# A change to a kernel

A Trainium2 kernel in raw Bass. Each change is traced through the code before it is run; then its result is given, and at the end why.

## The inputs

The reference program's inputs, by name, type and shape:

~~~text
x: float32 [1250, 1024]
src: int32 [41250]
dst: int32 [41250]
edge_weight: float32 [41250]
L0_gnn_bias: float32 [1024]
L0_mix_W_qkv: float32 [1024, 3072]
L0_mix_qn_w: float32 [1024]
L0_mix_kn_w: float32 [1024]
L0_mix_W_out: float32 [1024, 1024]
L0_mix_b_out: float32 [1024]
L0_ffn_norm_scale: float32 [1024]
L0_ffn_gate_w: float32 [1024, 8]
L0_ffn_gate_b: float32 [8]
L0_ffn_mlp1_w: float32 [8, 1024, 512]
L0_ffn_mlp1_b: float32 [8, 512]
L0_ffn_mlp2_w: float32 [8, 256, 1024]
L0_ffn_mlp2_b: float32 [8, 1024]
~~~

## The kernel

This version passes the check below. Parts that the changes do not touch are left out, as marked.

~~~python
from contextlib import ExitStack
import concourse.bass as bass
from concourse import mybir
F32 = mybir.dt.float32
F16 = mybir.dt.float16
I32 = mybir.dt.int32
U32 = mybir.dt.uint32
ALU = mybir.AluOpType
ACT = mybir.ActivationFunctionType
AX = mybir.AxisListType
ENG = mybir.EngineType
P = 128
N, D = 1250, 1024
TT = 125
NT = N // TT
KT = D // P
# ... lines 17 to 19 left out
E, HID = 8, 256
# ... lines 21 to 29 left out
STEPS = (GROUPS + 2) * G
# ... lines 31 to 43 left out
BLOCKS = (2 * N + E * (P - 1)) // P
SX = 32.0
SW = 256.0
ST = 16.0
# ... lines 48 to 52 left out
A_AT = 40000
# ... lines 54 to 57 left out
def build_gps_layer(nc, x, edges, gnn_bias, w_qkv, qn_w, kn_w, w_flat, b_out,
# ... lines 59 to 63 left out
    with ExitStack() as ctx:
        arena = ctx.enter_context(nc.sbuf_tensor("arena", [P, TOP // 4], F32))
        bank = [ctx.enter_context(nc.psum_tensor(f"bank{b}", [P, 512], F32)) for b in range(6)]
        windows = ctx.enter_context(nc.psum_tensor("windows", [P, G * P], F32))
        bank += [windows[:, 0:512], windows[:, 512:1024]]
        sem = lambda name: ctx.enter_context(nc.semaphore(name))
# ... lines 70 to 84 left out
        class Place:
            def __init__(self, at, end):
                self.at, self.end = at, end
            def __call__(self, shape, dt=F32):
                n = 2 if dt == F16 else 4
                for s in shape:
                    n *= s
                v = view(self.at, shape, dt)
                self.at += -(-n // 32) * 32
                assert self.at <= self.end, (self.at, self.end)
                return v
        S = Place(S_AT, TOP)
        ident = S([P])
        ones = S([P])
        upper = S([P])
# ... lines 100 to 140 left out
        w_first = C([3]); w_last = C([3]); ends_i = C([3, 2], I32); n_win = C([3]); first = C([3])
        past = C([3]); shift = C([3])
        pick = C([3, STEPS], F16)
        step_iota = C([STEPS])
        win_pick = C([3, STEPS], F16)
        win_f = C([STEPS])
        wsc = C([STEPS])
        B = Place(B_AT, C_AT)
        part = [B([2, HALF], F16) for _ in range(2)]
        wide = [view(one_hot_at, [PIECE]), view(stage_at, [PIECE]), view(B_AT, [PIECE]), view(xs_late_at, [PIECE])]
        knw = B([D])
        kw = B([512])
        kt_ = [B([D], F16) for _ in range(2)]
        vt_ = [B([PAIRS, 130], F16) for _ in range(2)]
        junk = B([512], F16)
        xs = [B([D]) for _ in range(2)] + xs_late
        B.at = B_AT + 2 * PIECE * 4
        acc_lo_part += [B([8 * P], F16) for _ in range(2)]
        wo = view(B_AT, [2, KT, D], F16)
        acc_hi_part = view(table_at, [WINDOWS // 8, 8 * P], F16)
        T = Place(table_at, TOP)
        xm = [T([D]) for _ in range(2)]
        tm = [T([D]) for _ in range(2)]
        xn2 = T([D])
        tt = T([KT, TT])
        logits = T([NT, E]); top_v = T([NT, E]); top_i = T([NT, E], U32)
        quarter.append(T([QUARTER]))
        quarter_part.append(T([2, QUARTER], F16))
        after_quarter = T.at
        bias_b = T([D]); scale_b = T([D])
        gate_f = T([KT * E])
        gate_bias = T([E])
        Q = Place(stage_at, after_quarter)
        usq = [Q([GW]) for _ in range(2)]
        qss = Q([3, GW])
        wg = view(C_AT, [2, KT, D], F16)
        slot_off = [B_AT, XNT_AT, A_AT + 40000]
        eslot = [(view(o, [2, KT * 512], F16), view(o + 16384, [2, 2 * D], F16)) for o in slot_off]
        arena16 = arena[:, :].bitcast(F16)
        C = Place(C_AT, S_AT)
        bias = C([3 * BIAS])
        T = C
        hb = T([2 * HID]); glu = T([HID]); lin = T([HID]); sg = T([HID]); act = T([HID])
        actT = T([2, 2, P], F16)
        blk_i = T([BLOCKS], I32); bias_i = T([BLOCKS], I32); exp_i = T([BLOCKS], I32); base_i = T([E + 1], I32)
        T2 = Place(table_at, TOP)
        rows = [T2([D]) for _ in range(2)]
        row_idx = [T2([1], I32) for _ in range(2)]
# ... lines 189 to 208 stand in the diff
        xt_psum = sem("xt_psum"); xt_hi = sem("xt_hi"); xt_done = sem("xt_done")
        wide_in = [sem(f"wide_in{b}") for b in range(4)]
        wkv_hi = sem("wkv_hi"); wkv_lo = sem("wkv_lo")
        stage_in = [sem(f"stage_in{h}") for h in range(2)]
# ... lines 213 to 223 left out
        qk_ready = sem("qk_ready"); q_sq = sem("q_sq"); m_mm = sem("m_mm"); m_hi = sem("m_hi"); m_done = sem("m_done")
# ... lines 225 to 232 left out
        xb_ready = sem("xb_ready"); mix_mm = sem("mix_mm"); x1_half = sem("x1_half")
        xn2_ready = sem("xn2_ready"); base_ready = sem("base_ready")
        base_out = [sem(f"base_out{h}") for h in range(2)]
        sd2_ready = sem("sd2_ready"); stat2_ready = sem("stat2_ready")
        t_ready = sem("t_ready")
# ... lines 238 to 244 stand in the diff
        row_in = [sem(f"row_in{h}") for h in range(2)]; idx_ready = sem("idx_ready")
        rt_psum = sem("rt_psum"); rt_hi = sem("rt_hi"); rt_done = sem("rt_done")
        h_mm = sem("h_mm"); h_evac = sem("h_evac"); glu_ready = sem("glu_ready"); sg_ready = sem("sg_ready")
        act_ready = sem("act_ready"); at_psum = sem("at_psum"); a_hi = sem("a_hi"); a_done = sem("a_done")
        y_mm = sem("y_mm"); y_ready = sem("y_ready")
        y_scaled = sem("y_scaled"); y_added = sem("y_added"); to_ready = sem("to_ready")
        probs_ready = sem("probs_ready"); prob_mm = sem("prob_mm"); p_ready = sem("p_ready")
# ... lines 252 to 254 left out
        START = 1
        class Steps:
            def __init__(self, eng, s):
                self.eng, self.s, self.base, self.n = eng, s, 0, 0
            def done(self, ins):
                self.n += 1
                ins.then_inc(self.s, 1)
                self.eng.wait_ge(self.s, self.base + self.n)
            def enter(self, i, per):
                self.start = self.base + self.n if not hasattr(self, "start") else self.start
                self.base, self.n, self.per = self.start + i * per, 0, per
            def leave(self, iters):
                assert self.n == self.per, (self.n, self.per)
                self.base, self.n = self.start + iters * self.per, 0
# ... lines 269 to 271 left out
        def tok(i, n=TT):
            return bass.ds(i * TT, n)
# ... lines 274 to 291 left out
        Q_AT = {}
        for u in range(11):
            if u in (1, 3, 5, 7, 9, 10):
                Q_AT[u, "mid"] = KV_GROUPS + len(Q_AT)
# ... lines 296 to 301 stand in the diff
            for a, b in ((0, 112), (112, TT)):
                eng.dma_start(to[a:b], frm[a:b]).then_inc(s, 16)
        def row_of(rows3, i):
            return rows3[bass.ds(i, 1)].rearrange("o p d -> (o p) d")
# ... lines 306 to 320 left out
        def _(sp):
# ... lines 322 to 325 left out
            def load_wkv(m):
# ... lines 327 to 329 left out
                sp.dma_start(wide_part(m), kv_rows[:, 4 * below:4 * below + 4, D + q * 512:D + (q + 1) * 512]).then_inc(wide_in[m % 4], 16)
# ... lines 331 to 356 left out
            def load_wq(t, h):
                if t > 0:
                    sp.wait_ge(q_mm, 6 * t + 3 * h - 3)
                for hl in range(2):
                    sp.dma_start(wq[h][:, hl].rearrange("p k c -> p (k c)"), split_dram[hl, t, :, h * D:(h + 1) * D]).then_inc(wq_in[h], 16)
            def load_wo(hl):
                for m in range(N_PIECE_O):
                    sp.dma_start(wo[:, hl, 2 * m:2 * m + 2, :], split_dram[hl, N_PIECE_Q + m].rearrange("p (k c) -> p k c", c=D)).then_inc(wo_in[hl], 16)
            def load_wg():
                for half in range(2):
                    for hl in range(2):
                        sp.dma_start(wg[:, hl, :, half * 512:half * 512 + 512],
                                     wg_dram[hl].rearrange("(k p c) -> p k c", p=P, c=D)[:, :, half * 512:half * 512 + 512]).then_inc(wg_in[half], 16)
# ... lines 370 to 406 left out
            sp.dma_start(gate_f, gate_w).then_inc(mixc_in, 16)
            sp.dma_start(gate_bias, gate_b.partition_broadcast(P)).then_inc(mixc_in, 16)
# ... lines 409 to 449 left out
            def load_bias(e, s):
                at = e % 3 * BIAS
                sp.dma_start(bias[:, at:at + 2 * HID], mlp1_b[e * 2 * HID:(e + 1) * 2 * HID].partition_broadcast(P)).then_inc(s, 16)
                sp.dma_start(bias[:, at + 2 * HID:at + BIAS], mlp2_b[e * D:(e + 1) * D].partition_broadcast(P)).then_inc(s, 16)
            sp.wait_ge(mix_mm, 2 * NT)
# ... lines 455 to 462 left out
            sp.wait_ge(spare_in, 16)
            for h in range(2):
                sp.wait_ge(quarter_out[h], 16 * QUARTERS)
            sp.sem_inc(t_whole, 1)
# ... lines 467 to 472 stand in the diff
                sp.sem_inc(expert_ready, 1)
            sp.wait_ge(count_in, 1)
            for e in range(3, E):
                done = sp.value_load(base_i[0:1, e - 2:e - 1], min_val=1, max_val=BLOCKS)
                sp.wait_ge(y_ready, START + done)
# ... lines 478 to 483 left out
        def _(pool):
            st = Steps(pool, pool_step)
            for s in (at_done,):
                pool.sem_inc(s, START)
            st.done(pool.memset(ident, 0.0))
            pool.affine_select(out=ident, in_=ident, pattern=[[-1, P]], compare_op=ALU.not_equal, fill=1.0,
                               base=0, channel_multiplier=1).then_inc(consts, 1)
            pool.memset(ones, 1.0).then_inc(consts, 1)
            st.done(pool.memset(upper, 1.0))
            pool.affine_select(out=upper, in_=upper, pattern=[[1, P]], compare_op=ALU.is_gt, fill=0.0,
                               base=0, channel_multiplier=-1).then_inc(consts, 1)
            pool.iota(step_iota, [[1, STEPS]], base=0, channel_multiplier=0,
                      allow_small_or_imprecise_dtypes=True).then_inc(consts, 1)
            pool.iota(col_iota, [[1, P], [0, 2]], base=0, channel_multiplier=0,
                      allow_small_or_imprecise_dtypes=True).then_inc(consts, 1)
            pool.memset(zeros, 0.0).then_inc(consts, 1)
            for tile_, v in ((eps_x, EPS_LN / (SX * SX)), (eps_k, EPS_Q * 65536.0), (eps_den, 64e-12 * EPS_Q),
                             (eps_b, EPS_LN), (eps_t, EPS_T / (ST * ST))):
                pool.memset(tile_, v).then_inc(consts, 1)
# ... lines 503 to 505 left out
            pool.wait_ge(kv_used, START + NT)
# ... lines 507 to 511 left out
            def attend_lo(j, g, unit):
                pool.wait_ge(at_hi, unit + 1)
                pool.tensor_tensor(ut16[:, j, bass.ds(2 * g + 1, 1), :].rearrange("p o n -> p (o n)"), att[j % 2],
                                   ut16[:, j, bass.ds(2 * g, 1), :].rearrange("p o n -> p (o n)"), ALU.subtract).then_inc(at_done, 1)
# ... lines 516 to 518 left out
            pool.tensor_tensor(bias_b, bias_b, tm[1], ALU.add).then_inc(mixc_ready, 1)
            pool.wait_ge(mixc_ready, 1)
            def mix_in(i, h, t):
                pool.wait_ge(xm_in[h], 32 * (t + 1))
                pool.tensor_tensor(xm[h][0:TT], xm[h][0:TT], bias_b[0:TT], ALU.add).then_inc(xb_ready, 1)
            def mix_out(i, h):
                pool.wait_ge(t_ready, i + 1)
                pool.tensor_tensor(xm[h][0:TT], xm[h][0:TT], xn2[0:TT], ALU.add).then_inc(base_ready, 1)
# ... lines 527 to 536 left out
            for t in range(1, NT // 2 - 1):
                for h in range(2):
                    i = 2 * t + h
                    attend_lo(4 * h, t + 1, PAIRS * (t + 1) + 4 * h)
                    mix_out(i - 1, 1 - h)
# ... lines 542 to 554 stand in the diff
                for c, at in enumerate(([o // 2 for o in slot_off], [0, BIAS, 2 * BIAS])):
                    pool.memset(moves[:, c, e:e + 1], float(at[(e + 1) % 3] - at[e % 3])).then_inc(route_iota, 1)
            pool.wait_ge(tokens_ready, 1)
            pool.wait_ge(t_whole, 1)
            def gather(b, s):
                pool.tensor_copy(row_idx[s], tok_of[:, bass.ds(b, 1)]).then_inc(idx_ready, 1)
                pool.wait_ge(idx_ready, b + 1)
                apart(pool)
                pool.indirect_dma_start(out=rows[s], out_offset=None, in_=t_dram,
                                        in_offset=bass.IndirectOffsetOnAxis(ap=row_idx[s], axis=0)).then_inc(row_in[s], 16)
            def add_block(b, s):
                pool.tensor_copy(to_idx[s], to_of[:, bass.ds(b, 1)]).then_inc(to_ready, 1)
# ... lines 567 to 571 left out
                pool.indirect_dma_start(out=out, out_offset=bass.IndirectOffsetOnAxis(ap=to_idx[s], axis=0), in_=ysb[s], in_offset=None,
                                        compute_op=ALU.add).then_inc(y_added, 16)
# ... lines 574 to 590 left out
        def _(pe):
            for s in (kv_used, gate_mm):
                pe.sem_inc(s, START)
            pe.wait_ge(consts, 11)
            rows_of = [P, P, LAST_ROWS]
            def first_counts():
                pe.wait_ge(table_step, 1)
                for r in range(3):
                    for q in range(r):
                        pe.matmul(bank[7][:, r:r + 1], ones[0:rows_of[q], :], n_win[0:rows_of[q], q:q + 1], start=(q == 0), stop=False)
                    mm = pe.matmul(bank[7][:, r:r + 1], upper[0:rows_of[r], :], n_win[0:rows_of[r], r:r + 1], start=(r == 0), stop=True)
                mm.then_inc(table_mm, 1)
            def table_column(c, b):
                terms = ((dst8, src_hi), (lo_c,), (ew_hi, ew_lo), (None,))[c]
                for r in range(3):
                    n = rows_of[r]
                    for term in terms:
                        lhs, rhs = (ones16[0:n, :], win_pick) if c == 3 else (term[0:n, r, :], pick)
                        mm = pe.matmul(bank[b][:, 0:STEPS], lhs, rhs[0:n, r, :], start=(r == 0 and term is terms[0]), stop=(r == 2 and term is terms[-1]))
                mm.then_inc(table_mm, 1)
            def xt_half(i, half):
                o = bank[xt_bank(i, half)]
                for k in range(4):
                    mm = pe.transpose(o[:, k * TT:(k + 1) * TT], xs[i % 4][0:TT, (4 * half + k) * P:(4 * half + k + 1) * P], ident[0:TT, 0:TT])
                mm.then_inc(xt_psum, 1)
            def kv_unit(i, b, c0, lower=None):
                for k in range(KT):
# ... lines 618 to 621 left out
                    for n, (l, r) in enumerate(((0, 0), (0, 1), (1, 0))):
                        mm = pe.matmul(bank[b][0:TT, :], xt[:, l, k, tok(i)], wkv[:, r, k, c0:c0 + 512],
                                       start=(k == 0 and n == 0), stop=(k == KT - 1 and n == 2))
                mm.then_inc(kv_mm, 1)
            def kv_sums():
                for p in range(PAIRS):
                    for l, r in ((0, 0), (0, 1), (1, 0)):
                        mm = pe.matmul(bank[3 + p // 3][:, (p % 3) * 130:(p % 3) * 130 + 129], kt_[l][0:TT, p * P:(p + 1) * P],
                                       vt_[r][0:TT, p, 0:129], start=False, stop=False, skip_group_check=True)
                mm.then_inc(kv_used, 1)
            def step_slots(n):
                _, slot = nc.values_load_multi_w_load_instructions(
# ... lines 634 to 636 left out
            def steps(n, zero_with=None, slot=None):
# ... lines 638 to 647 left out
                for j in range(G):
# ... lines 649 to 651 left out
                    mm = pe.matmul(o, key_lo, lo, start=False, stop=False, skip_group_check=True)
# ... lines 653 to 717 left out
            def kv_turn():
                pe.wait_ge(kvn_ready, 1)
                for p in range(PAIRS):
                    mm = pe.transpose(bank[3 + p // 4][:, (p % 4) * P:(p % 4 + 1) * P], kvn[:, p, :], ident)
                mm.then_inc(kvt_psum, 1)
            def wo_fold(n):
# ... lines 724 to 730 left out
                for c, (l, r) in enumerate(((0, 0), (0, 1), (1, 0))):
                    mm = pe.matmul(bank[fold_bank(n)][:, :], kvt[:, l, k * P:(k + 1) * P], wo[:, r, k, half * 512:half * 512 + 512], start=(c == 0), stop=(c == 2))
# ... lines 733 to 743 left out
            def q_units(t, first=False, last=False):
                for u in range(6):
# ... lines 746 to 750 left out
                    for k in range(KT):
# ... lines 752 to 755 left out
                        for c, (l, r) in enumerate(((0, 0), (1, 0), (0, 1))):
                            mm = pe.matmul(bank[u % 3][:, 0:n], wq[h][:, l, k, :], xt[:, r, k, a:a + n],
                                           start=(k == 0 and c == 0), stop=(k == KT - 1 and c == 2))
                    mm.then_inc(q_mm, 1)
# ... lines 760 to 782 left out
            def attend_part(t, h, o, half, a, b):
                c0 = half * 512
                for k in range(a, b):
                    for c, (l, r) in enumerate(((0, 0), (0, 1), (1, 0))):
                        mm = pe.matmul(o[half][0:TT, :], ut16[:, k, bass.ds(2 * t + l, 1), h * TT:(h + 1) * TT].rearrange("p o n -> p (o n)"),
                                       wo[:, r, k, c0:c0 + 512], start=False, stop=(k == KT - 1 and c == 2))
                if b == KT:
                    mm.then_inc(mix_mm, 1)
            pe.wait_ge(acc_done, START + GROUPS)
            pe.wait_ge(wg_in[0], 32)
            pe.wait_ge(q_evac, START + 3 * KT)
# ... lines 794 to 800 left out
            pe.wait_ge(at_f, START + 4)
# ... lines 802 to 807 left out
            pe.wait_ge(at_done, START + PAIRS)
# ... lines 809 to 811 left out
            def mix_tile(i, h, t, attend=True):
# ... lines 813 to 817 left out
                if h == 0:
                    pe.wait_ge(at_done, START + PAIRS * (t + 1))
# ... lines 820 to 824 left out
            def gate_tile(i, h):
                pe.wait_ge(t_ready, i + 1)
                if not (isinstance(i, int) and i == 0):
                    pe.wait_ge(tt_done, 2 * i)
                for k in range(KT):
                    mm = pe.transpose(bank[4 + k // 4][:, (k % 4) * TT:(k % 4 + 1) * TT], tm[h][0:TT, k * P:(k + 1) * P], ident[0:TT, 0:TT])
# ... lines 831 to 852 stand in the diff
            mm.then_inc(token_mm, 1)
            pe.wait_ge(probs_ready, 1)
            for u in range(2 * NT):
                for c in range(2):
                    mm = pe.matmul(bank[1][:, 0:BLOCKS], place_hot[0:TT, u, :], block_p[0:TT, c, u, :], start=(u == 0 and c == 0), stop=(u == 2 * NT - 1 and c == 1))
            mm.then_inc(prob_mm, 1)
            def row_T(b, s, q):
                pe.wait_ge(row_in[s], 16 * (q + 1))
                for k in range(KT):
                    mm = pe.transpose(bank[2 + 2 * s + k // 4][:, (k % 4) * P:(k % 4 + 1) * P], rows[s][:, k * P:(k + 1) * P], ident)
                mm.then_inc(rt_psum, 1)
            def up(b, s, off, half):
# ... lines 865 to 867 left out
                for k in range(4 * half, 4 * half + 4):
                    for c, (l, r) in enumerate(((0, 0), (0, 1), (1, 0))):
                        mm = pe.matmul(bank[6][:, :], rowT[s][:, l, k, :], arena16[:, bass.ds(off + (r * KT + k) * 512, 512)],
                                       start=(k == 0 and c == 0), stop=(k == KT - 1 and c == 2))
                if half == 1:
                    mm.then_inc(h_mm, 1)
            def act_T(b):
                pe.wait_ge(act_ready, b + 1)
                for k in range(2):
                    mm = pe.transpose(bank[7][:, k * P:(k + 1) * P], act[:, k * P:(k + 1) * P], ident)
                mm.then_inc(at_psum, 1)
            def down(b):
                off = pe.value_load(blk_i[0:1, bass.ds(b, 1)], min_val=0, max_val=TOP // 2 - 12288)
                pe.wait_ge(a_done, b + 1)
                pe.wait_ge(y_ready, START + b)
                for half in range(2):
                    for k in range(2):
                        for c, (l, r) in enumerate(((0, 0), (0, 1), (1, 0))):
                            mm = pe.matmul(bank[half][:, :], actT[:, l, k, :], arena16[:, bass.ds(off + 8192 + r * 2048 + k * D + half * 512, 512)],
                                           start=(k == 0 and c == 0), stop=(k == 1 and c == 2))
                mm.then_inc(y_mm, 1)
            def expert_block(b, s, q, first=False, last=False):
                off = pe.value_load(blk_i[0:1, bass.ds(b, 1)], min_val=0, max_val=TOP // 2 - 12288)
                need = pe.value_load(exp_i[0:1, bass.ds(b, 1)], min_val=0, max_val=E)
# ... lines 892 to 911 left out
        def _(act_e):
            a_ = act_e
            st = Steps(a_, act_step)
            for s in (q_evac,):
                a_.sem_inc(s, START)
# ... lines 917 to 924 left out
            def row_sums(i):
# ... lines 926 to 929 left out
                a_.activation(st_[:, 1:2], st_[:, 0:1], ACT.Copy, scale=-1.0 / D).then_inc(row_mean, 1)
# ... lines 931 to 1187 left out
        def _(v):
# ... lines 1189 to 1214 left out
            def window_picks():
# ... lines 1216 to 1219 left out
                for r in range(3):
                    st.done(v.tensor_scalar(pick[:, r, :], step_iota, first[:, r:r + 1], None, ALU.is_ge))
                    st.done(v.scalar_tensor_tensor(pick[:, r, :], step_iota, past[:, r:r + 1], pick[:, r, :], ALU.is_lt, ALU.mult))
                    ins = v.scalar_tensor_tensor(win_pick[:, r, :], step_iota, shift[:, r:r + 1], pick[:, r, :], ALU.add, ALU.mult)
# ... lines 1224 to 1278 left out
            def accumulate(n):
                s = n % 2
                _, at = nc.values_load_multi_w_load_instructions(
# ... lines 1282 to 1396 left out
            def key_sums():
                v.wait_ge(kv_used, START + NT)
                for b in range(3):
                    n = min(3, PAIRS - 3 * b)
                    ins = v.tensor_scalar(ks_sum[:, 3 * b:3 * b + n], bank[3 + b][:, 0:390].rearrange("p (a b) -> p a b", b=130)[:, 0:n, P], 2.0 ** -12, 1e-30,
# ... lines 1402 to 1407 left out
                for b in range(3):
                    n = min(3, PAIRS - 3 * b)
                    for r0 in (0, 64):
                        ins = v.tensor_tensor(kvn[r0:r0 + 64, 3 * b:3 * b + n, r0:r0 + 64],
# ... lines 1412 to 1414 left out
            def kvt_lo():
                for b in range(2):
                    c = slice(4 * b * P, 4 * (b + 1) * P)
                    v.wait_ge(kvt_hi, b + 1)
                    ins = v.tensor_tensor(kvt[:, 1, c], bank[3 + b][:, :], kvt[:, 0, c], ALU.subtract)
                ins.then_inc(kvt_ready, 1)
            def fold_lo(n):
# ... lines 1422 to 1424 left out
                v.scalar_tensor_tensor(wo[:, 1, k, c], bank[fold_bank(n)][:, :], FOLD, wo[:, 0, k, c], ALU.mult, ALU.subtract).then_inc(m_done, 1)
            def acc_part_lo(k):
                v.wait_ge(acc_hi, k + 1)
                v.tensor_tensor(acc_lo_part[k], w_acc[:, k * D:(k + 1) * D], acc_hi_part[:, k, :], ALU.subtract).then_inc(acc_lo, 1)
            def q_unit(t, u):
# ... lines 1430 to 1432 left out
                v.wait_ge(q_split, START + 6 * t + u)
                v.tensor_tensor(qss[:, g, 0:n], qss[:, g, 0:n], usq[u % 2][:, 0:n], ALU.add).then_inc(q_split, 1)
            def attend_unit(j, g, unit):
# ... lines 1436 to 1440 left out
                if unit >= 2:
                    v.wait_ge(at_done, START + unit - 1)
                st.done(v.tensor_tensor(a, o[:, 0:AW], eps_row[:, cols], ALU.add))
# ... lines 1444 to 1470 left out
            def add_half(i, h, half):
# ... lines 1472 to 1474 left out
                v.wait_ge(mix_mm, 2 * i + half + 1)
                v.scalar_tensor_tensor(xm[h][0:TT, c], o[0:TT, :], 1.0 / (SX * SW), xm[h][0:TT, c], ALU.mult, ALU.add).then_inc(x1_half, 1)
            def mix_norm(i, t, h):
# ... lines 1478 to 1486 left out
                v.tensor_scalar(xn2[0:TT], xm[h][0:TT], ln_mv[0:TT, h, 0:1], ln_rs[0:TT, h, :], ALU.subtract, ALU.mult).then_inc(xn2_ready, 1)
                v.wait_ge(sd2_ready, 2 * i + 2)
                st.done(v.reciprocal(tiny[0:TT, 2:3], tiny[0:TT, 1:2]))
                v.wait_ge(t_out[h], 32 * t)
                v.wait_ge(xn2_ready, i + 1)
# ... lines 1492 to 1499 stand in the diff
            for j in range(2):
                attend_unit(j, 1, PAIRS + j)
            for half in range(2):
# ... lines 1503 to 1510 left out
            for i in range(2, NT - 2):
                t, h = divmod(i, 2)
                unit = PAIRS * (t + 1) + 4 * h
                qs = list(quarters(i))
                attend_unit(4 * h, t + 1, unit)
# ... lines 1516 to 1521 stand in the diff
                attend_unit(4 * h + 2, t + 1, unit + 2)
                quarter_split(qs[2])
                add_half(i, h, 0)
                attend_unit(4 * h + 3, t + 1, unit + 3)
                quarter_split(qs[3])
                add_half(i, h, 1)
                for q in qs[4:]:
                    quarter_split(q)
# ... lines 1530 to 1537 stand in the diff
                add_half(i, i % 2, 1)
                for q in quarters(i, 4):
# ... lines 1540 to 1608 stand in the diff
            st.done(v.tensor_tensor(prob[0:TT, 1, :], pe_[0:TT], prob[0:TT, 0, :], ALU.mult))
            st.done(v.tensor_copy(p_hl[0:TT, 0, :], flat(prob[0:TT])))
            st.done(v.tensor_tensor(p_hl[0:TT, 1, :], flat(prob[0:TT]), p_hl[0:TT, 0, :], ALU.subtract))
            for c in range(2):
                ins = v.tensor_tensor(block_p[0:TT, c], block_hot[0:TT], p_hl[0:TT, c, :].unsqueeze(2).to_broadcast([TT, 2 * NT, BLOCKS]), ALU.mult)
            ins.then_inc(probs_ready, 1)
            v.wait_ge(prob_mm, 1)
            st.done(v.tensor_copy(p_of, bank[1][:, 0:BLOCKS]))
            v.sem_inc(p_ready, 1)
            def row_lo(b, s):
                for q in range(2):
                    v.wait_ge(rt_hi, 2 * b + q + 1)
                    ins = v.tensor_tensor(rowT[s][:, 1, 4 * q:4 * q + 4, :], bank[2 + 2 * s + q][:, :].rearrange("p (k n) -> p k n", n=P),
                                          rowT[s][:, 0, 4 * q:4 * q + 4, :], ALU.subtract)
                ins.then_inc(rt_done, 1)
            def swiglu(b):
                at = v.value_load(bias_i[0:1, bass.ds(b, 1)], min_val=0, max_val=2 * BIAS)
                v.wait_ge(h_mm, b + 1)
                v.scalar_tensor_tensor(hb, bank[6][:, :], 1.0 / (ST * SW), bias[:, bass.ds(at, 2 * HID)], ALU.mult, ALU.add).then_inc(h_evac, 1)
# ... lines 1628 to 1631 left out
                st.done(v.scalar_tensor_tensor(lin, lin, 1.0, glu, ALU.add, ALU.mult))
# ... lines 1633 to 1635 left out
            def act_lo(b):
                v.wait_ge(a_hi, b + 1)
                v.tensor_tensor(actT[:, 1, :, :], bank[7][:, 0:2 * P].rearrange("p (k n) -> p k n", n=P), actT[:, 0, :, :], ALU.subtract).then_inc(a_done, 1)
            def evac_y(b, s):
                at = v.value_load(bias_i[0:1, bass.ds(b, 1)], min_val=0, max_val=2 * BIAS)
# ... lines 1641 to 1643 left out
                for half in range(2):
                    ins = v.scalar_tensor_tensor(ysb[s][:, half * 512:half * 512 + 512], bank[half][:, :], 1.0 / (SX * SW),
                                                 bias[:, bass.ds(at + 2 * HID + half * 512, 512)], ALU.mult, ALU.add)
                ins.then_inc(y_ready, 1)
# ... lines 1648 to 1708 left out
~~~

## The check

Each version is built for the chip and then run in the instruction-level simulator with its race detector on. The run must end, and the outputs must be finite and agree with the reference within bounds. A version can fail by a data race, a semaphore race, a deadlock, NaN or inf, wrong values, a read of memory that it has not written, or a refusal by the build. The simulator fills memory that was never written with NaN and refuses most reads of bytes that still belong to an earlier tile.

## Change 1, to the kernel above

~~~diff
--- before.py
+++ after.py
@@ -189,20 +189,21 @@
         rowT = [T2([2, KT, P], F16) for _ in range(2)]
         ysb = [T2([D]) for _ in range(2)]
         to_idx = [T2([1], I32) for _ in range(2)]
+        W = Place(A_AT + 40000, A_AT + 40000 + 8 * D)
+        e_iota = W([NT, E]); idx_f = W([NT, E]); oh = [W([NT, E]) for _ in range(2)]; both = W([NT, E]); run = W([NT + 1, E])
+        slot_f = W([2, NT]); slot_i = W([2, NT], I32); slot_p = W([2, 2, NT], I32); slot_pf = W([2, 2, NT])
+        place_iota = W([P]); place_hot = W([2 * NT, P], F16)
         R = Place(24576, A_AT)
-        oh = [R([NT, E]) for _ in range(2)]
-        both = R([NT, E]); rank = R([NT, E]); tot = R([NT, E]); pre = R([NT, E])
-        cnt = R([E]); cnt_i = R([E], I32); nblk = R([E]); cum = R([E + 1])
+        cnt_i = R([E], I32); nblk = R([E]); cum = R([E + 1]); steps_of = R([E + 1, E]); upto = R([E + 1, E]); cum_of = R([2 * NT]); cum_hot = [R([NT, E]) for _ in range(2)]; block_f = R([2 * NT])
         ge = R([BLOCKS, E - 1]); moved = R([BLOCKS, E - 1]); moves = R([2, E - 1])
-        e_iota = R([NT, E]); b_iota = R([BLOCKS]); expf = R([BLOCKS]); expf2 = R([BLOCKS]); offf = R([2, BLOCKS])
-        slot_f = R([2 * NT]); slot_i = R([2 * NT], I32); tok_of = R([BLOCKS], I32)
+        b_iota = R([BLOCKS]); expf = R([BLOCKS]); expf2 = R([BLOCKS]); offf = R([2, BLOCKS])
+        tok_of = R([BLOCKS], I32)
         to_of = R([BLOCKS], I32); p_of = R([BLOCKS]); tok_f = R([BLOCKS]); empty = R([BLOCKS]); spare_row = R([1])
-        slot_p = R([2, 2 * NT], I32); slot_pf = R([2, 2 * NT])
-        place_iota = R([P]); token_f = R([NT])
-        place_hot = R([2 * NT, P], F16); block_token = R([2 * NT, BLOCKS], F16); block_hot = R([2 * NT, BLOCKS])
+        token_f = R([NT])
+        block_token = R([2 * NT, BLOCKS], F16); block_hot = R([2 * NT, BLOCKS])
         R2 = Place(A_AT, A_AT + 40000)
         block_p = R2([2, 2 * NT, BLOCKS], F16); p_hl = R2([2, 2 * NT], F16)
-        prob = R([2, NT]); pe_ = R([NT]); pden = R([NT]); idx_f = R([NT, E])
+        prob = R([2, NT]); pe_ = R([NT]); pden = R([NT])
         passed = sem("passed"); table_in = sem("table_in"); consts = sem("consts")
         x_in = [sem(f"x_in{b}") for b in range(4)]
         xn_first = sem("xn_first"); xn_ready = sem("xn_ready"); row_sum = sem("row_sum"); row_mean = sem("row_mean"); row_sq = sem("row_sq"); row_var = sem("row_var"); row_sd = sem("row_sd"); row_rs = sem("row_rs"); stat_ready = sem("stat_ready"); sd_ready = sem("sd_ready")
@@ -238,7 +239,7 @@
         t_out = [sem(f"t_out{h}") for h in range(2)]
         tt_psum = sem("tt_psum"); tt_done = sem("tt_done")
         gate_mm = sem("gate_mm"); gate_done = sem("gate_done")
-        route_iota = sem("route_iota"); route_mm = sem("route_mm")
+        route_iota = sem("route_iota"); rank_iota = sem("rank_iota"); rank_mm = sem("rank_mm"); route_mm = sem("route_mm")
         count_in = sem("count_in"); route_exp = sem("route_exp"); pexp_in = sem("pexp_in")
         slots_ready = sem("slots_ready"); token_mm = sem("token_mm"); tokens_ready = sem("tokens_ready")
         w_slot_in = sem("w_slot_in"); expert_ready = sem("expert_ready")
@@ -296,6 +297,7 @@
             Q_AT[u, "end"] = KV_GROUPS + len(Q_AT)
         assert len(Q_AT) == Q_GROUPS
         FIRST_SPLIT = 11
+        FIRST_RANKS = NT - 3
         def splits(unit):
             return range(max(3 * (unit - FIRST_SPLIT), 0), min(3 * (unit - FIRST_SPLIT) + 3, KT))
         def tile_dma(eng, to, frm, s):
@@ -467,6 +469,8 @@
             sp.wait_ge(gate_done, START + NT)
             sp.wait_ge(row_in[1], 16)
             for e in (1, 2):
+                if e == 2:
+                    sp.wait_ge(prob_mm, 1)
                 load_expert(e, w_slot_in)
                 load_bias(e, w_slot_in)
                 sp.wait_ge(w_slot_in, 128 * (e + 1))
@@ -542,13 +546,15 @@
                     for j in range(4 * h + 1, 4 * h + 4):
                         attend_lo(j, t + 1, PAIRS * (t + 1) + j)
                     mix_in(i + 1, 1 - h, (i + 1) // 2)
+            pool.wait_ge(m_mm, 2 * KT)
+            pool.iota(e_iota, [[0, NT], [1, E]], base=0, channel_multiplier=0, allow_small_or_imprecise_dtypes=True).then_inc(rank_iota, 1)
+            pool.iota(place_iota, [[1, P]], base=0, channel_multiplier=0, allow_small_or_imprecise_dtypes=True).then_inc(rank_iota, 1)
             mix_out(NT - 3, 1)
             mix_out(NT - 2, 0)
             mix_in(NT - 1, 1, NT // 2 - 1)
             mix_out(NT - 1, 1)
             pool.wait_ge(mix_mm, 2 * NT)
-            for tile_, pattern, mult in ((e_iota, [[0, NT], [1, E]], 0), (b_iota, [[1, BLOCKS]], 0),
-                                         (place_iota, [[1, P]], 0), (token_f, [[TT, NT]], 1), (spare_row, [[1, 1]], 1)):
+            for tile_, pattern, mult in ((b_iota, [[1, BLOCKS]], 0), (token_f, [[TT, NT]], 1), (spare_row, [[1, 1]], 1)):
                 pool.iota(tile_, pattern, base=1 if tile_ is token_f else N + 1 if tile_ is spare_row else 0, channel_multiplier=mult,
                           allow_small_or_imprecise_dtypes=True).then_inc(route_iota, 1)
             for e in range(E - 1):
@@ -831,22 +837,28 @@
                 mm.then_inc(tt_psum, 1)
             def gate_logits(i):
                 pe.wait_ge(tt_done, 2 * (i + 1))
-                pe.wait_ge(gate_done, START + i)
+                pe.wait_ge(gate_done, START + max(i - 1, 0))
                 for k in range(KT):
-                    mm = pe.matmul(bank[6][0:TT, 0:E], tt[:, k, :], gate_f[:, k * E:(k + 1) * E], start=(k == 0), stop=(k == KT - 1))
+                    mm = pe.matmul(bank[6 + i % 2][0:TT, 0:E], tt[:, k, :], gate_f[:, k * E:(k + 1) * E], start=(k == 0), stop=(k == KT - 1))
                 mm.then_inc(gate_mm, 1)
+            def ranks(a, b):
+                o, flat = bank[2][0:TT, a * E:b * E], lambda v: v[0:TT, a:b].rearrange("p a b -> p (a b)")
+                pe.matmul(o, upper[0:TT, 0:TT], flat(both), start=True, stop=False)
+                return pe.matmul(o, ones[0:TT, 0:TT], flat(run), start=False, stop=True)
             gate_tile(0, 0)
             pe.wait_ge(mixc_in, 80)
             for i in range(2, NT):
                 mix_tile(i, i % 2, i // 2, attend=i < NT - 2)
                 gate_logits(i - 2)
                 gate_tile(i - 1, 1 - i % 2)
+            pe.wait_ge(route_mm, 1)
+            ranks(0, FIRST_RANKS).then_inc(rank_mm, 1)
             gate_logits(NT - 2)
             gate_tile(NT - 1, 1)
             gate_logits(NT - 1)
-            pe.wait_ge(route_mm, 1)
-            pe.matmul(bank[0][0:TT, 0:NT * E], upper[0:TT, 0:TT], both[0:TT].rearrange("p a b -> p (a b)"), start=True, stop=True)
-            pe.matmul(bank[1][:, 0:NT * E], ones[0:TT, :], both[0:TT].rearrange("p a b -> p (a b)"), start=True, stop=True).then_inc(route_mm, 1)
+            pe.wait_ge(route_mm, 2)
+            pe.matmul(bank[1][:, 0:E], ones[0:TT, :], run[0:TT, NT, :], start=True, stop=True).then_inc(rank_mm, 1)
+            ranks(FIRST_RANKS, NT).then_inc(rank_mm, 1)
             pe.wait_ge(slots_ready, 1)
             for u in range(2 * NT):
                 mm = pe.matmul(bank[4][:, 0:BLOCKS], place_hot[0:TT, u, :], block_token[0:TT, u, :], start=(u == 0), stop=(u == 2 * NT - 1))
@@ -1492,8 +1504,43 @@
                 v.scalar_tensor_tensor(tm[h][0:TT], xn2[0:TT], tiny[0:TT, 2:3], scale_b[0:TT], ALU.mult, ALU.mult).then_inc(t_ready, 1)
             def gate(i):
                 v.wait_ge(gate_mm, START + i + 1)
-                v.scalar_tensor_tensor(logits[0:TT, bass.ds(i, 1), :].rearrange("p a b -> p (a b)"), bank[6][0:TT, 0:E], 1.0 / ST, gate_bias[0:TT],
+                v.scalar_tensor_tensor(logits[0:TT, i, :], bank[6 + i % 2][0:TT, 0:E], 1.0 / ST, gate_bias[0:TT],
                                        ALU.mult, ALU.add).then_inc(gate_done, 1)
+            def top_two(a, b):
+                v.wait_ge(gate_done, START + b)
+                for i in range(a, b):
+                    ins = v.max(top_v[0:TT, i, :], logits[0:TT, i, :])
+                st.done(ins)
+                for i in range(a, b):
+                    ins = v.max_index(top_i[0:TT, i, :], top_v[0:TT, i, :], logits[0:TT, i, :])
+                st.done(ins)
+            def choices(a, b):
+                st.done(v.tensor_copy(idx_f[0:TT, a:b], top_i[0:TT, a:b]))
+                for c in range(2):
+                    ins = v.tensor_tensor(oh[c][0:TT, a:b], e_iota[0:TT, a:b], idx_f[0:TT, a:b, c:c + 1].to_broadcast([TT, b - a, E]), ALU.is_equal)
+                st.done(ins)
+                ins = v.tensor_tensor(both[0:TT, a:b], oh[0][0:TT, a:b], oh[1][0:TT, a:b], ALU.add)
+                for i in range(a, b):
+                    st.done(ins)
+                    ins = v.tensor_tensor(run[0:TT, i + 1, :], run[0:TT, i, :], both[0:TT, i, :], ALU.add)
+                ins.then_inc(route_mm, 1)
+            def places(a, b):
+                for c in range(2):
+                    ins = v.tensor_tensor(cum_hot[c][0:TT, a:b], oh[c][0:TT, a:b], bank[2][0:TT, a * E:b * E].rearrange("p (a b) -> p a b", b=E), ALU.mult)
+                st.done(ins)
+                for c in range(2):
+                    ins = v.tensor_reduce(slot_f[0:TT, c, a:b], cum_hot[c][0:TT, a:b], AX.X, ALU.add)
+                st.done(ins)
+                st.done(v.tensor_copy(slot_i[0:TT, :, a:b], slot_f[0:TT, :, a:b]))
+                v.tensor_scalar(slot_p[0:TT, 0, :, a:b], slot_i[0:TT, :, a:b], P - 1, None, ALU.bitwise_and)
+                st.done(v.tensor_scalar(slot_p[0:TT, 1, :, a:b], slot_i[0:TT, :, a:b], 7, None, ALU.logical_shift_right))
+                for q in range(2):
+                    ins = v.tensor_copy(slot_pf[0:TT, q, :, a:b], slot_p[0:TT, q, :, a:b])
+                st.done(ins)
+                for c in range(2):
+                    ins = v.tensor_tensor(place_hot[0:TT, c * NT + a:c * NT + b], place_iota[0:TT].unsqueeze(1).to_broadcast([TT, b - a, P]),
+                                          slot_pf[0:TT, 0, c, a:b].unsqueeze(2).to_broadcast([TT, b - a, P]), ALU.is_equal)
+                return ins
             def quarter_split(q):
                 v.wait_ge(quarter_hi, q + 1)
                 v.scalar_tensor_tensor(quarter_part[q % 2][:, 1, :], quarter[q % 2], SW, quarter_part[q % 2][:, 0, :], ALU.mult, ALU.subtract).then_inc(quarter_lo, 1)
@@ -1516,6 +1563,7 @@
                 mix_norm(i - 1, (i - 1) // 2, 1 - h)
                 if i > 2:
                     gate(i - 3)
+                    top_two(i - 3, i - 2)
                 quarter_split(qs[0])
                 attend_unit(4 * h + 1, t + 1, unit + 1)
                 quarter_split(qs[1])
@@ -1530,8 +1578,13 @@
             for i in range(NT - 2, NT):
                 mix_norm(i - 1, (i - 1) // 2, 1 - i % 2)
                 gate(i - 3)
+                top_two(i - 3, i - 2)
                 for q in quarters(i, 0, 3):
                     quarter_split(q)
+                if i == NT - 1:
+                    v.wait_ge(rank_iota, 2)
+                    st.done(v.memset(run[:, 0, :], 0.0))
+                    choices(0, FIRST_RANKS)
                 add_half(i, i % 2, 0)
                 for q in quarters(i, 3, 4):
                     quarter_split(q)
@@ -1540,69 +1593,55 @@
                     quarter_split(q)
             mix_norm(NT - 1, NT // 2 - 1, 1)
             gate(NT - 3)
+            v.wait_ge(rank_mm, 1)
+            v.wait_ge(mix_mm, 2 * NT)
+            places(0, FIRST_RANKS)
             gate(NT - 2)
+            top_two(NT - 3, NT - 1)
+            v.wait_ge(route_iota, 3 + 2 * (E - 1))
+            st.done(v.tensor_tensor(upto, b_iota[:, 0:E + 1].unsqueeze(2).to_broadcast([P, E + 1, E]), e_iota[:, 0:1, :].to_broadcast([P, E + 1, E]), ALU.is_gt))
             gate(NT - 1)
-            v.wait_ge(gate_done, START + NT)
-            v.wait_ge(route_iota, 5 + 2 * (E - 1))
-            for i in range(NT):
-                ins = v.max(top_v[0:TT, i, :], logits[0:TT, i, :])
+            top_two(NT - 1, NT)
+            choices(FIRST_RANKS, NT)
+            v.tensor_tensor(pe_[0:TT], top_v[0:TT, :, 1], top_v[0:TT, :, 0], ALU.subtract).then_inc(route_exp, 1)
+            v.wait_ge(rank_mm, 2)
+            st.done(v.tensor_scalar(cnt_i, bank[1][:, 0:E], float(P - 1), None, ALU.add))
+            st.done(v.tensor_scalar(cnt_i, cnt_i, 7, None, ALU.logical_shift_right))
+            st.done(v.tensor_scalar(nblk, cnt_i, 1.0, None, ALU.max))
+            st.done(v.tensor_tensor(steps_of, upto, nblk.unsqueeze(1).to_broadcast([P, E + 1, E]), ALU.mult))
+            st.done(v.tensor_reduce(cum, steps_of, AX.X, ALU.add))
+            v.wait_ge(rank_mm, 3)
+            places(FIRST_RANKS, NT)
+            for c in range(2):
+                ins = v.tensor_tensor(cum_hot[c][0:TT], oh[c][0:TT], cum[0:TT, 0:E].unsqueeze(1).to_broadcast([TT, NT, E]), ALU.mult)
             st.done(ins)
-            for i in range(NT):
-                ins = v.max_index(top_i[0:TT, i, :], top_v[0:TT, i, :], logits[0:TT, i, :])
+            for c in range(2):
+                ins = v.tensor_reduce(cum_of[0:TT, c * NT:(c + 1) * NT], cum_hot[c][0:TT], AX.X, ALU.add)
             st.done(ins)
-            v.tensor_tensor(pe_[0:TT], top_v[0:TT, :, 1], top_v[0:TT, :, 0], ALU.subtract).then_inc(route_exp, 1)
-            st.done(v.tensor_copy(flat(idx_f[0:TT]), flat(top_i[0:TT])))
+            st.done(v.tensor_tensor(block_f[0:TT], cum_of[0:TT], slot_pf[0:TT, 1].rearrange("p a b -> p (a b)"), ALU.add))
+            st.done(v.tensor_tensor(block_hot[0:TT], b_iota[0:TT].unsqueeze(1).to_broadcast([TT, 2 * NT, BLOCKS]),
+                                    block_f[0:TT].unsqueeze(2).to_broadcast([TT, 2 * NT, BLOCKS]), ALU.is_equal))
             for c in range(2):
-                ins = v.tensor_tensor(oh[c][0:TT], e_iota[0:TT], idx_f[0:TT, :, c:c + 1].to_broadcast([TT, NT, E]), ALU.is_equal)
-            st.done(ins)
-            v.tensor_tensor(flat(both[0:TT]), flat(oh[0][0:TT]), flat(oh[1][0:TT]), ALU.add).then_inc(route_mm, 1)
-            v.wait_ge(route_mm, 2)
-            v.memset(pre[:, 0, :], 0.0)
-            st.done(v.tensor_copy(flat(tot), bank[1][:, 0:NT * E]))
-            for i in range(1, NT):
-                st.done(v.tensor_tensor(pre[:, i, :], pre[:, i - 1, :], tot[:, i - 1, :], ALU.add))
-            st.done(v.tensor_tensor(cnt, pre[:, NT - 1, :], tot[:, NT - 1, :], ALU.add))
-            st.done(v.tensor_scalar(cnt_i, cnt, float(P - 1), None, ALU.add))
-            st.done(v.tensor_scalar(cnt_i, cnt_i, 7, None, ALU.logical_shift_right))
-            v.memset(cum[:, 0:1], 0.0)
-            st.done(v.tensor_scalar(nblk, cnt_i, 1.0, None, ALU.max))
-            for e in range(E):
-                st.done(v.tensor_tensor(cum[:, e + 1:e + 2], cum[:, e:e + 1], nblk[:, e:e + 1], ALU.add))
+                ins = v.tensor_tensor(block_token[0:TT, c * NT:(c + 1) * NT], block_hot[0:TT, c * NT:(c + 1) * NT],
+                                      token_f[0:TT].unsqueeze(2).to_broadcast([TT, NT, BLOCKS]), ALU.mult)
+            ins.then_inc(slots_ready, 1)
             v.tensor_copy(base_i, cum)
             v.memset(offf[:, 1, :], 0.0)
             v.memset(offf[:, 0, :], float(slot_off[0] // 2))
             st.done(v.tensor_tensor(ge, b_iota.unsqueeze(2).to_broadcast([P, BLOCKS, E - 1]),
                                     cum[:, 1:E].unsqueeze(1).to_broadcast([P, BLOCKS, E - 1]), ALU.is_ge))
             st.done(v.tensor_reduce(expf, ge, AX.X, ALU.add))
+            v.wait_ge(token_mm, 1)
+            v.tensor_scalar(tok_of, bank[4][:, 0:BLOCKS], -1.0, 0.0, ALU.add, ALU.max).then_inc(tokens_ready, 1)
+            st.done(v.tensor_copy(tok_f, bank[4][:, 0:BLOCKS]))
+            st.done(v.tensor_scalar(empty, tok_f, 0.5, spare_row, ALU.is_lt, ALU.mult))
+            v.scalar_tensor_tensor(to_of, tok_f, -1.0, empty, ALU.add, ALU.add)
             for c, to in enumerate((blk_i, bias_i)):
                 st.done(v.tensor_tensor(moved, ge, moves[:, c:c + 1, :].to_broadcast([P, BLOCKS, E - 1]), ALU.mult))
                 st.done(v.tensor_reduce(expf2, moved, AX.X, ALU.add))
                 v.tensor_tensor(to, expf2, offf[:, c, :], ALU.add)
             st.done(v.tensor_copy(exp_i, expf))
             v.sem_inc(count_in, 1)
-            st.done(v.tensor_tensor(flat(rank[0:TT]), bank[0][0:TT, 0:NT * E], flat(pre[0:TT]), ALU.add))
-            st.done(v.scalar_tensor_tensor(rank[0:TT], cum[0:TT, 0:E].unsqueeze(1).to_broadcast([TT, NT, E]), float(P), rank[0:TT], ALU.mult, ALU.add))
-            for c in range(2):
-                st.done(v.tensor_tensor(flat(oh[c][0:TT]), flat(oh[c][0:TT]), flat(rank[0:TT]), ALU.mult))
-                ins = v.tensor_reduce(slot_f[0:TT, c * NT:(c + 1) * NT], oh[c][0:TT], AX.X, ALU.add)
-            st.done(ins)
-            st.done(v.tensor_copy(slot_i[0:TT], slot_f[0:TT]))
-            v.tensor_scalar(slot_p[0:TT, 0, :], slot_i[0:TT], P - 1, None, ALU.bitwise_and)
-            st.done(v.tensor_scalar(slot_p[0:TT, 1, :], slot_i[0:TT], 7, None, ALU.logical_shift_right))
-            st.done(v.tensor_copy(flat(slot_pf[0:TT]), flat(slot_p[0:TT])))
-            v.tensor_tensor(place_hot[0:TT], place_iota[0:TT].unsqueeze(1).to_broadcast([TT, 2 * NT, P]),
-                            slot_pf[0:TT, 0, :].unsqueeze(2).to_broadcast([TT, 2 * NT, P]), ALU.is_equal)
-            st.done(v.tensor_tensor(block_hot[0:TT], b_iota[0:TT].unsqueeze(1).to_broadcast([TT, 2 * NT, BLOCKS]),
-                                    slot_pf[0:TT, 1, :].unsqueeze(2).to_broadcast([TT, 2 * NT, BLOCKS]), ALU.is_equal))
-            for c in range(2):
-                ins = v.tensor_tensor(block_token[0:TT, c * NT:(c + 1) * NT], block_hot[0:TT, c * NT:(c + 1) * NT],
-                                      token_f[0:TT].unsqueeze(2).to_broadcast([TT, NT, BLOCKS]), ALU.mult)
-            ins.then_inc(slots_ready, 1)
-            v.wait_ge(token_mm, 1)
-            v.tensor_scalar(tok_of, bank[4][:, 0:BLOCKS], -1.0, 0.0, ALU.add, ALU.max).then_inc(tokens_ready, 1)
-            st.done(v.tensor_copy(tok_f, bank[4][:, 0:BLOCKS]))
-            st.done(v.tensor_scalar(empty, tok_f, 0.5, spare_row, ALU.is_lt, ALU.mult))
-            v.scalar_tensor_tensor(to_of, tok_f, -1.0, empty, ALU.add, ALU.add)
             v.wait_ge(pexp_in, 1)
             st.done(v.tensor_scalar(pden[0:TT], pe_[0:TT], 1.0, None, ALU.add))
             st.done(v.reciprocal(prob[0:TT, 0, :], pden[0:TT]))
~~~

### Trace

1. Hunks in order.
- Views: `W` opens at `A_AT + 40000` with 8·D bytes, for `e_iota`, `idx_f`, `oh`, `both`, `run`, the slot views, `place_iota` and `place_hot`. `R` loses these, except `run`, which is new, and gains `steps_of`, `upto`, `cum_of`, `cum_hot`, `block_f`.
- Semaphores: `rank_iota` and `rank_mm` are added. `FIRST_RANKS = NT - 3` is 7.
- SP: expert 2's load waits `prob_mm`.
- Pool: two iotas move earlier, behind `m_mm`; three remain later.
- PE: gate logits alternate banks 6 and 7; `ranks` uses bank 2, counts use bank 1.
- Vector: the helpers `top_two`, `choices`, `places`; calls inside the mix loop; the routing tail is rebuilt, and `count_in` moves after `tokens_ready`.

2. W bytes. Seven views of 80, 80, 80, 80, 80, 88 and 20 floats start with five of 320 (1600), then `run` 11·8·4 = 352, giving 1952. `slot_f` and `slot_i` are 80 bytes rounded to 96 each, giving 2144. `slot_p` and `slot_pf` are 160 each, giving 2464. `place_iota` adds 512 for 2976, and `place_hot` adds 20·128·2 = 5120 for 8096. (The opening count is six views plus the slot views, not seven of one kind; the bytes stand.) The limit is 8192, so the assert holds. `R` sheds the 5 KiB of `place_hot` and gains about 1.4 KiB, so it fits.

3. Can expert 2's weights overwrite `W`? `slot_off[2]` is exactly `A_AT + 40000`. `place_hot` is read last by the PE token and probability matmuls, and `mm.then_inc(prob_mm, 1)` follows the last of them. `probs_ready` precedes those and follows the vector reads of `oh`, `slot_pf` and `e_iota`. `sp.wait_ge(prob_mm, 1)` therefore closes that side. Expert 1 goes to `XNT_AT`, outside `W`.

Does that wait deadlock? `prob_mm` needs `probs_ready`, which needs `token_mm` and `pexp_in`. Neither comes from SP's later instructions. The PE issues the probability matmuls before any expert block. No cycle is printed.

4. What owned `W` before? Pool waits `m_mm` for 2·KT = 16, the end of the fold matmuls, before writing the iotas. The address map of the region is left out, so the earlier owner cannot be named. The vector engine's first write, `v.memset(run[:, 0, :], 0.0)`, stands behind `rank_iota` 2, so it inherits pool's order. The rest of `W` is written after that as well.

5. Gate banks. `gate_logits(i)` waits `START + max(i - 1, 0)`. For i = 0 and 1 it waits START, and the banks are 6 and 7. For i = 2 it waits START + 1, so gate 0 has left bank 6. For i = 9 it waits START + 8, so gates 0 to 7 are done, and gate 7 was bank 7's last reader. Parity agrees on both sides: `bank[6 + i % 2]`. Whether attention still uses bank 7 in the mix loop depends on left-out lines.

6. `top_two` counts. At i = 3 it runs gate 0 and then waits START + 1. At i = 6 it runs gate 3 and waits START + 4. At i = 9 it runs gate 6 and waits START + 7. After the loop come gate 7, gate 8 and `top_two(7, 9)` at START + 9, then gate 9 and START + 10. Every wait is reachable at its point. `choices(0, 7)` at i = 9 reads tiles 0 to 6, all of them found. `e_iota` is ready by `rank_iota`.

7. `choices` dependencies. At i = a, `st.done` waits for `both`; each later trip waits for the previous `run`. The final `run` write increments `route_mm` with no local wait. Does `choices(7, 10)` then read `run[7]` stale? The Trainium skill (the VectorE page) warns that DRAIN does not make a same-engine read-after-write safe. Here `v.wait_ge(rank_mm, 1)` intervenes, and the PE raises it only after `pe.wait_ge(route_mm, 1)`, so the write has completed. Closed by that chain.

8. `route_mm` values. The vector engine raises it to 1 and then 2, and PE no longer raises it. The PE waits are 1 and 2. `rank_mm` is raised by PE alone: first ranks 1, counts 2, last ranks 3. The vector waits 1, 2, 3 before bank 2, bank 1 and bank 2. Matmuls complete in program order, so each value means one group.

9. Bank 2. The first ranks write columns 0 to 55; the second write 56 to 79 with `start=True`, which clears has-written bits over the bank but leaves data. The vector's reads in `places(0, 7)` are awaited by `st.done` before `choices(7, 10)` raises `route_mm` to 2, so no read overlaps the second write. Is bank 2 free when the first ranks run? `route_mm` 1 precedes the vector's `add_half(9, ...)`. If tile 9's mix used bank 2 this would destroy it, but the bank choice in `mix_tile` and `add_half` is left out, so this cannot be decided. Bank 1 is written after `route_mm` 2, hence after the `add_half` reads.

10. PE and vector cycle at the end. PE: mix 9, logits 7, gate tile 8, wait `route_mm` 1, ranks, logits 8, tile 9, logits 9. The vector raises `route_mm` 1 at i = 9 after gate 6, whose logits PE issued at i = 8. `t_ready` 9 comes from `mix_norm(8)`, earlier in that same trip. The vector's gate 7 needs logits 7, which PE issues before its wait. Then `rank_mm` 1 is reachable. Gates 8 and 9 need `t_ready` 10 from `mix_norm(9)`, already issued. The `route_iota` total is 3 + 2·7 = 17, raised by pool after `mix_mm` 20 and `mix_out(9)`. No cycle.

11. R region timing. `cum_hot` is the first `R` write on the vector engine; it follows `v.wait_ge(mix_mm, 2 * NT)`. `upto` comes later and reads `b_iota` after `route_iota` 17. The old code gated `R` by the same mix completion, through pool's iota wait.

12. Arithmetic. `run[i]` holds per-partition counts of earlier tiles; `ones` sums it over 125 partitions and `upper` adds the exclusive rank within the tile. That equals the old bank 0 plus `pre`. The count matmul over `run[10]` gives all tiles' totals on 128 partitions. `upto[k, e]` is k > e, so `cum[k]` sums blocks of e < k, with cum[0] = 0 and 9 entries; BLOCKS is 3516 // 128 = 27, so `b_iota[:, 0:9]` exists. The old slot was 128·cum + rank; its low 7 bits are rank & 127 and its block is cum + (rank >> 7), which `block_f` forms. Flattening `slot_pf[0:TT, 1]` gives c·NT + i, matching `place_hot` and `block_token`.

13. Operand legality and local hazards. `places` has one PSUM input per instruction, which the Trainium skill's PSUM page allows for VectorE. `cum_hot` is reused after its reductions pass `st.done`. `slot_pf` is awaited before `place_hot` and `block_f`. `place_hot` itself has no own wait, but later vector instructions are awaited on a strict FIFO engine before `slots_ready`. `oh` is no longer overwritten, so its reuse with `cum` is sound.

14. The moved `count_in`. It needs `token_mm`, which needs only `slots_ready`, raised earlier. `base_i`, `blk_i`, `bias_i` and `exp_i` are written before `st.done` on `exp_i`, and then `v.sem_inc(count_in, 1)`. `to_of` also precedes it. PE raises `token_mm` without waiting for `count_in`, so this closes.

15. Weighing. Every printed chain closes. The riskiest new access is the `W` overlay on expert slot 2, closed by `sp.wait_ge(prob_mm, 1)` at the end and by `pool.wait_ge(m_mm, 2 * KT)` at the start. What stays open is bank 2 against tile 9's mix and bank 7 against attention, both behind left-out lines. The forecast is a pass, with a PSUM race as the chief alternative.

Verdict before the run: it passes the check (chance of passing: 77 in 100).

### Result

The version passed the check. It also gave the right result on a Trainium2 chip.

## Why change 1 passed

A near version failed with a data race:

~~~text
PsumBankConflict: PSUM bank conflict (core 0): PE WRITE(windows) and the earlier DVE READ(windows) both use PSUM bank 6, partitions 0-31, and nothing orders them: the earlier instruction is DVE instruction #809 and engine PE is only synchronized with DVE instructions through #799.
[cut]
~~~

From that version to this one:

~~~diff
--- before.py
+++ after.py
@@ -840,8 +840,8 @@
                 pe.wait_ge(gate_done, START + max(i - 1, 0))
                 for k in range(KT):
-                    mm = pe.matmul(bank[6][0:TT, i % 2 * E:i % 2 * E + E], tt[:, k, :], gate_f[:, k * E:(k + 1) * E], start=(k == 0), stop=(k == KT - 1))
+                    mm = pe.matmul(bank[6 + i % 2][0:TT, 0:E], tt[:, k, :], gate_f[:, k * E:(k + 1) * E], start=(k == 0), stop=(k == KT - 1))
                 mm.then_inc(gate_mm, 1)
             def ranks(a, b):
-                o, flat = bank[7][0:TT, a * E:b * E], lambda v: v[0:TT, a:b].rearrange("p a b -> p (a b)")
+                o, flat = bank[2][0:TT, a * E:b * E], lambda v: v[0:TT, a:b].rearrange("p a b -> p (a b)")
                 pe.matmul(o, upper[0:TT, 0:TT], flat(both), start=True, stop=False)
                 return pe.matmul(o, ones[0:TT, 0:TT], flat(run), start=False, stop=True)
@@ -1505,5 +1505,5 @@
             def gate(i):
                 v.wait_ge(gate_mm, START + i + 1)
-                v.scalar_tensor_tensor(logits[0:TT, i, :], bank[6][0:TT, i % 2 * E:i % 2 * E + E], 1.0 / ST, gate_bias[0:TT],
+                v.scalar_tensor_tensor(logits[0:TT, i, :], bank[6 + i % 2][0:TT, 0:E], 1.0 / ST, gate_bias[0:TT],
                                        ALU.mult, ALU.add).then_inc(gate_done, 1)
             def top_two(a, b):
@@ -1527,5 +1527,5 @@
             def places(a, b):
                 for c in range(2):
-                    ins = v.tensor_tensor(cum_hot[c][0:TT, a:b], oh[c][0:TT, a:b], bank[7][0:TT, a * E:b * E].rearrange("p (a b) -> p a b", b=E), ALU.mult)
+                    ins = v.tensor_tensor(cum_hot[c][0:TT, a:b], oh[c][0:TT, a:b], bank[2][0:TT, a * E:b * E].rearrange("p (a b) -> p a b", b=E), ALU.mult)
                 st.done(ins)
                 for c in range(2):
@@ -1600,5 +1600,4 @@
             top_two(NT - 3, NT - 1)
             v.wait_ge(route_iota, 3 + 2 * (E - 1))
-            v.memset(cum[:, 0:1], 0.0)
             st.done(v.tensor_tensor(upto, b_iota[:, 0:E + 1].unsqueeze(2).to_broadcast([P, E + 1, E]), e_iota[:, 0:1, :].to_broadcast([P, E + 1, E]), ALU.is_gt))
             gate(NT - 1)
~~~

The easiest place to break is the relaxed wait in `gate_logits`. `pe.wait_ge(gate_done, START + max(i - 1, 0))` lets PE write the logits of tile i while the vector engine still reads those of tile i-1.

The passing version puts them in `bank[6 + i % 2]`. At i = 2 the wait is START + 1, so gate 0 has left bank 6. At i = 9 it is START + 8, so gate 7, the last earlier reader of bank 7, is done.

The near version has the same wait but separates the tiles only by columns, `i % 2 * E`, inside bank 6. Its message names a PE write and an earlier DVE read, both in bank 6, partitions 0-31, with PE synchronized only through #799 while the read is #809. The message does not name the tiles; the pair is likely gate i-1's read and gate i's matmul.

The deciding rule is in the message and on the skill's PSUM page: PSUM is guarded by bank and quadrant, so disjoint columns of one bank still collide. The kernel before the change also used bank 6 alone, but its wait `START + i` drained every earlier gate first. Moving the ranks from bank 7 to bank 2 leaves bank 7 free for the odd gates.

The trace in hindsight. The forecast was right. Step 5 decided it, by matching the wait START + i - 1 with bank parity. Step 10 has a false line: "Gates 8 and 9 need `t_ready` 10"; `gate_tile(8)` waits `t_ready` 9, and only tile 9 needs 10. Step 3 says "`probs_ready` precedes those" of the token and probability matmuls; the token matmuls are issued before PE waits for it. Neither changes a conclusion. The sums of 8096 bytes, 17 and 27 recount correctly. Steps 4, 5 and 9 left the earlier owner of `W`, bank 7 against attention and bank 2 against tile 9's mix to left-out lines. The simulator's pass shows no race there in the run; the chip run shows only a right result.

To carry over. When a wait is loosened by one trip so that TensorE may write while VectorE still reads, check that the two trips use different PSUM banks, since separate columns of one bank do not separate them. Then check that the loosened wait still covers the last reader of the bank being reused.
